# A change to a kernel

A Trainium2 kernel in Tile for eight cores. Each change is traced through the code before it is run; then its result is given, and at the end why.

## The inputs

From the reference program:

~~~python
kernel_name = 'mk_macaron_d1_jaxref_r8_1ec511'
~~~

The reference program's inputs, by name, type and shape, before any split over the cores:

~~~text
L0_attn_x: bfloat16 [2, 512, 512]
L0_attn_norm_w: bfloat16 [512]
L0_attn_in_proj_w: bfloat16 [18560, 512]
L0_attn_conv_w: bfloat16 [10240, 4]
L0_attn_conv_b: bfloat16 [10240]
L0_attn_dt_bias: bfloat16 [128]
L0_attn_A_log: bfloat16 [128]
L0_attn_Dp: bfloat16 [128]
L0_attn_gnorm_w: bfloat16 [8192]
L0_attn_out_proj_w: bfloat16 [512, 8192]
L0_ffn_A: bfloat16 [8, 16, 512]
L0_ffn_B: bfloat16 [8, 512, 16]
L0_ffn_Wr: bfloat16 [8, 512]
L0_ffn_br: bfloat16 [8]
~~~

## The kernel

This version passes the check below. Parts that the changes do not touch are left out, as marked.

~~~python
import ml_dtypes
import numpy as np
from concourse import bass, mybir
BF = mybir.dt.bfloat16
F16 = mybir.dt.float16
F32 = mybir.dt.float32
ACT = mybir.ActivationFunctionType
ALU = mybir.AluOpType
AX = mybir.AxisListType
GROUPS = [list(range(8))]
# ... lines 11 to 16 stand in the diff
        "L0_attn_x": (None, m, None),
        "L0_attn_dt_bias": (m,),
        "L0_attn_A_log": (m,),
        "L0_attn_Dp": (m,),
        "L0_attn_gnorm_w": (m,),
        "L0_attn_out_proj_w": (None, m),
    }
# ... lines 24 to 30 stand in the diff
    t["mask"] = (k[None, :] >= k[:, None]).astype(ml_dtypes.bfloat16)
    mv = np.zeros((128, 16, 128), np.float16)
    for p in range(2):
        for h in range(16):
            mv[p * 16 + h, h, :] = 1
    half = np.arange(64)
    mv[64:, :, :] = np.where((k // 2)[None, :] < half[:, None], NEG, 0.0).astype(np.float16)[:, None, :]
    t["mv"] = mv.reshape(128, 2048)
    st = np.zeros((128, 128), np.float16)
# ... lines 40 to 45 stand in the diff
    x_in = ins["L0_attn_x"]
    w_in = ins["L0_attn_in_proj_w"]
    w_out = ins["L0_attn_out_proj_w"]
    out = outs[0]
    tabs = {n: nc.inline_tensor(v, name=f"tab_{n}") for n, v in _tables().items()}
    with (
        tc.sbuf_pool(name="const", bufs=1) as cp,
        tc.tile_pool(name="dram", bufs=1, space=bass.MemoryType.DRAM) as dp,
        tc.psum_pool(name="psum", bufs=2) as pp,
    ):
        def ps_mm():
            return pp.tile([128, 512], F32, tag="mm", name="mm")
        def ps_tp(dt=BF, shape=(128, 1024)):
            return pp.tile(list(shape), dt, tag="tp", name="tp")
        def ps_q():
            return pp.tile([128, 512], F32, tag="q", name="q", bufs=4)
        early = tc.sbuf_pool(name="early", bufs=1)
        ep = early.__enter__()
        pid = nc.sync.partition_id()
        x0 = cp.tile([128, 512], BF, name="x0")
        nc.scalar.dma_start(out=x0[:], in_=x_in[:, :, :].rearrange("b t d -> (b t) d"))
        ident = cp.tile([128, 128], BF, name="ident")
        nc.scalar.dma_start(out=ident[:], in_=tabs["ident"][:, :])
        an = ep.tile([128, 512], BF, name="an")
        nc.scalar.dma_start(out=an[:], in_=ins["L0_ffn_A"][:, :, :].rearrange("h r d -> (h r) d"))
        nc.scalar.preload_act_table_set("natural_log_exp_and_others")
        wrn = ep.tile([8, 512], BF, name="wrn")
        nc.gpsimd.dma_start(out=wrn[:], in_=ins["L0_ffn_Wr"][:, :])
        br_b = cp.tile([128, 8], BF, name="br_b")
        nc.gpsimd.dma_start(out=br_b[:], in_=ins["L0_ffn_br"][:].partition_broadcast(128))
        nw = cp.tile([128, 4], F32, name="nw")
        nc.gpsimd.dma_start(out=nw[:], in_=ins["L0_attn_norm_w"][:].rearrange("(k p) -> p k", p=128))
        dtb = cp.tile([128, 16], F32, name="dtb")
        nc.gpsimd.dma_start(out=dtb[:], in_=ins["L0_attn_dt_bias"][:].partition_broadcast(128))
        alog = cp.tile([128, 16], F32, name="alog")
        nc.gpsimd.dma_start(out=alog[:], in_=ins["L0_attn_A_log"][:].partition_broadcast(128))
        wdn = ep.tile([16, 512], BF, name="wdn")
        nc.sync.dma_start(out=wdn[:], in_=w_in[bass.ds(pid * 16 + 18432, 16), :])
        bnat = ep.tile([128, 4, 8, 16], BF, name="bnat")
        wn = []
        for pr in range(9):
            t = ep.tile([128, 2, 512], BF, name=f"wn{pr}")
            if pr == 0:
                nc.sync.dma_start(out=t[:, 0], in_=w_in[bass.ds(pid * 128 + 16384, 128), :])
                nc.sync.dma_start(out=t[:, 1], in_=w_in[bass.ds(pid * 128 + 17408, 128), :])
            else:
                base = 8192 + (pr - 1) * 256 if pr < 5 else (pr - 5) * 256
                nc.sync.dma_start(
# ... lines 94 to 137 stand in the diff
        nc.vector.memset(eps2[:], EPS * EPS)
        one = cp.tile([128, 1], F32, name="one")
        nc.vector.memset(one[:], 1.0)
        onebf = cp.tile([128, 1], BF, name="onebf")
        nc.vector.memset(onebf[:], 1.0)
        ones = cp.tile([128, 128], F32, name="ones")
        nc.gpsimd.memset(ones[:], 1.0)
        onesb = cp.tile([128, 128], BF, name="onesb")
        nc.gpsimd.memset(onesb[:], 1.0)
# ... lines 147 to 153 stand in the diff
        def layernorm_stats(xt, p0, n):
            s6 = small([128, 6], "s6")
            mv2 = small([128, 2], "mv2")
            r = slice(p0, p0 + n)
            nc.vector.bn_stats(s6[r], xt[r])
            nc.vector.bn_aggr(mv2[r], s6[r])
            lnv = small([128, 1], "lnv")
            rstd = small([128, 1], "rstd")
            nc.scalar.activation(lnv[r], mv2[r, 1:2], ACT.Ln, bias=eps[r])
            nc.scalar.activation(rstd[r], lnv[r], ACT.Exp, scale=-0.5)
            return mv2, rstd
        awt = cp.tile([128, 4, 136], BF, name="awt")
        bf8 = cp.tile([128, 512], BF, name="bf8")
        def ffn(xt, p0, n, result):
            r = slice(p0, p0 + n)
            mv2, rstd = layernorm_stats(xt, p0, n)
            z = small([128, 512], "z", BF)
            nc.vector.tensor_scalar(
                out=z[r], in0=xt[r], scalar1=mv2[r, 0:1], scalar2=rstd[r], op0=ALU.subtract, op1=ALU.mult
            )
            yield
            tp = ps_tp()
            tv = tp[:, 0 : 4 * n].rearrange("p (k t) -> p k t", k=4)
            for k in range(4):
                nc.tensor.transpose(tv[:, k], z[r, k * 128 : (k + 1) * 128], ident[r, p0 : p0 + n])
            zt = small([128, 4, 128], "zt", BF)
            nc.vector.tensor_copy(zt[:, :, 0:n], tv)
            yield
            pl = ps_tp(F32, (128, 512))
# ... lines 183 to 185 left out
            nc.vector.tensor_tensor(out=lg[r], in0=pl[r, 128:136], in1=br_b[r], op=ALU.add)
            nmx = small([128, 1], "nmx")
            nc.vector.reduce_max(nmx[r], lg[r], axis=AX.X, negate=True)
            e = small([128, 8], "e")
            se = small([128, 1], "se")
            nc.scalar.activation(e[r], lg[r], ACT.Exp, bias=nmx[r], accum_out=se[r])
            rs = small([128, 1], "rs")
            nc.vector.reciprocal(rs[r], se[r])
            low = small([128, 128], "low", BF)
            nc.vector.scalar_tensor_tensor(
                out=low[r].rearrange("p (h r) -> p h r", h=8),
                in0=pl[r, 0:128].rearrange("p (h r) -> p h r", h=8),
                scalar=rs[r],
                in1=e[r].unsqueeze(2).to_broadcast([n, 8, 16]),
                op0=ALU.mult,
                op1=ALU.mult,
            )
            yield
            tp = ps_tp()
            nc.tensor.transpose(tp[:, 0:n], low[r], ident[r, p0 : p0 + n])
            lt = small([128, 128], "lt", BF)
            nc.vector.tensor_copy(lt[:, 0:n], tp[:, 0:n])
            yield
            po = ps_tp(F32, (128, 512))
            nc.tensor.matmul(po[r, :], lt[:, 0:n], bf8[:], start=True, stop=True)
            result.append(po)
        wT = cp.tile([128, 4, 2320], BF, tag="wT", name="wT")
        def w_dt():
            tp = pp.tile([128, 1024], BF, tag="q", name="wtp", bufs=4)
            for k in range(4):
                nc.tensor.transpose(tp[:, k * 16 : (k + 1) * 16], wdn[:, k * 128 : (k + 1) * 128], ident[0:16, 0:16])
            nc.scalar.copy(wT[:, :, 2304:2320], tp[:, 0:64].rearrange("p (k c) -> p k c", k=4))
        def w_pair(pr, act):
            tp = pp.tile([128, 1024], BF, tag="q", name="wtp", bufs=4)
            tv = tp[:].rearrange("p (k c) -> p k c", k=4)
            for jj in range(2):
                for k in range(4):
                    nc.tensor.transpose(
                        tv[:, k, jj * 128 : (jj + 1) * 128], wn[pr][:, jj, k * 128 : (k + 1) * 128], ident[:]
                    )
            (nc.scalar.copy if act else nc.vector.tensor_copy)(wT[:, :, pr * 256 : (pr + 1) * 256], tv)
        woT = cp.tile([128, 8, 512], BF, name="woT")
        def w_out_pair(kk):
            tp = pp.tile([128, 1024], BF, tag="q", name="wtp", bufs=4)
            for a in range(2):
                for q in range(4):
                    nc.tensor.transpose(
                        tp[:, a * 512 + q * 128 : a * 512 + (q + 1) * 128],
                        won[:, q, (kk + a) * 128 : (kk + a + 1) * 128],
                        ident[:],
                    )
            for a in range(2):
                nc.vector.tensor_scalar(
                    out=woT[:, kk + a],
                    in0=tp[:, a * 512 : (a + 1) * 512],
                    scalar1=gn[:, kk + a : kk + a + 1],
                    scalar2=None,
                    op0=ALU.mult,
                )
        got = []
        chain = ffn(x0, 0, 128, got)
        next(chain)
        next(chain)
        tp = ps_tp()
        tpv = tp[:, 0:544].rearrange("p (k c) -> p k c", k=4)
        for k in range(4):
            nc.tensor.transpose(tpv[:, k, 0:128], an[:, k * 128 : (k + 1) * 128], ident[:])
            nc.tensor.transpose(tpv[:, k, 128:136], wrn[:, k * 128 : (k + 1) * 128], ident[0:8, 0:8])
        nc.vector.tensor_copy(awt[:], tpv)
        next(chain)
        w_dt()
        w_pair(0, True)
        next(chain)
        tp = ps_tp()
        for q in range(4):
            nc.tensor.transpose(tp[:, q * 128 : (q + 1) * 128], bnat[:, q].rearrange("p h r -> p (h r)"), ident[:])
        nc.vector.tensor_scalar(out=bf8[:], in0=tp[:, 0:512], scalar1=8.0, scalar2=None, op0=ALU.mult)
        for _ in chain:
# ... lines 264 to 267 left out
        x1 = cp.tile([128, 512], F32, name="x1")
        nc.vector.tensor_tensor(out=x1[:], in0=po[:], in1=x0[:], op=ALU.add)
        s6 = small([128, 6], "s6")
        mv2 = small([128, 2], "mv2")
        nc.vector.bn_stats(s6[:], x1[:])
        nc.vector.bn_aggr(mv2[:], s6[:])
        lns = small([128, 1], "lns")
        s = small([128, 1], "s")
        nc.scalar.activation(lns[:], mv2[:, 1:2], ACT.Ln, scale=1.0 + EPS, bias=eps2[:])
        nc.scalar.activation(s[:], lns[:], ACT.Exp, scale=-0.5)
        lnv = small([128, 1], "lnv")
        rstd = small([128, 1], "rstd")
        nc.scalar.activation(lnv[:], mv2[:, 1:2], ACT.Ln, bias=eps[:])
        nc.scalar.activation(rstd[:], lnv[:], ACT.Exp, scale=-0.5)
        h = ep.tile([128, 512], BF, name="h")
        nc.vector.tensor_scalar(
            out=h[:], in0=x1[:], scalar1=mv2[:, 0:1], scalar2=s[:], op0=ALU.subtract, op1=ALU.mult
        )
        w_pair(3, True)
        tp = ps_tp()
        hmine = cp.tile([128, 4, 128], BF, name="hmine")
        for k in range(4):
            nc.tensor.transpose(tp[:, k * 128 : (k + 1) * 128], h[:, k * 128 : (k + 1) * 128], ident[:])
        for k in range(4):
            nc.vector.tensor_scalar(
                out=hmine[:, k], in0=tp[:, k * 128 : (k + 1) * 128], scalar1=nw[:, k : k + 1], scalar2=None, op0=ALU.mult
            )
        hT = cp.tile([128, 8, 4, 128], BF, tag="hT", name="hT")
        with tc.collective(replica_groups=GROUPS, shared_outs=[hT[:]], sems=1) as cc:
# ... lines 297 to 315 stand in the diff
            t = cp.tile([128, 16, 128], F16, name=f"mv{i}")
# ... lines 317 to 355 stand in the diff
        dec = cp.tile([128, 8, 16], F32, name="dec")
        e_d = dp.tile([8, 16, 128], BF, name="e_d")
        ipT = wp.tile([64, 8, 128], F16, name="ipT")
        def dt_chain():
            pd = ps_mm()
            for q in range(8):
                b, c = divmod(q, 4)
                for hh in range(2):
                    for k in range(4):
                        nc.tensor.matmul(
                            pd[hh * 64 : (hh + 1) * 64, q * 16 : (q + 1) * 16],
                            hT[:, 2 * c + hh, k, b * 64 : (b + 1) * 64],
                            wT[:, k, 2304:2320],
                            start=k == 0,
                            stop=k == 3,
                        )
            pdv = pd[:, 0:128].rearrange("p (q h) -> p q h", q=8)
            z = dtile("dz")
            nc.vector.tensor_tensor(out=z[:], in0=pdv, in1=dtb[:].unsqueeze(1).to_broadcast([128, 8, 16]), op=ALU.add)
            az = dtile("daz")
# ... lines 376 to 381 stand in the diff
            nc.vector.tensor_tensor(
                out=av[:], in0=dtv[:], in1=nega[:].unsqueeze(1).to_broadcast([128, 8, 16]), op=ALU.mult
            )
            nc.vector.tensor_scalar(out=av[:], in0=av[:], scalar1=-1.0, scalar2=A_FLOOR, op0=ALU.mult, op1=ALU.max)
            lndt = dtile("lndt")
            nc.vector.tensor_scalar(out=lndt[:], in0=dtv[:], scalar1=1e-18, scalar2=None, op0=ALU.max)
            nc.scalar.activation(lndt[:], lndt[:], ACT.Ln)
            yield
            pc = ps_tp(F32, (128, 512))
            avf = av[:].rearrange("p q h -> p (q h)")
# ... lines 392 to 397 stand in the diff
            nc.vector.tensor_tensor(out=jp[:], in0=lndt[:], in1=acs[:], op=ALU.subtract)
            pk = wp.tile([128, 8, 64], F16, name="pk")
            nc.vector.tensor_copy(pk[:, :, 0:16], jp[:])
            nc.vector.tensor_tensor(out=pk[:, :, 16:32], in0=jp[:], in1=pk[:, :, 0:16], op=ALU.subtract)
            nc.vector.tensor_copy(pk[:, :, 32:48], acs[:])
            nc.vector.tensor_tensor(out=pk[:, :, 48:64], in0=acs[:], in1=pk[:, :, 32:48], op=ALU.subtract)
            ei = dtile("ei", BF)
            nc.scalar.activation(ei[:], acs[:], ACT.Exp)
            nc.scalar.activation(dA[:], pcv[:, 1], ACT.Exp)
            nc.vector.tensor_tensor(out=dec[:], in0=jp[:], in1=pcv[:, 1], op=ALU.add)
            yield
            tpk = ps_tp(F16)
            for q in range(8):
                nc.tensor.transpose(tpk[0:64, q * 128 : (q + 1) * 128], pk[:, q, :], ident16[:])
            nc.scalar.copy(ipT[32:64], tpk[32:64, :].rearrange("p (q j) -> p q j", q=8))
            nc.vector.tensor_copy(st[0:32], tpk[0:32, :].rearrange("p (q j) -> p q j", q=8))
            nc.scalar.activation(dec[:], dec[:], ACT.Exp)
            tpe = ps_tp()
# ... lines 416 to 421 stand in the diff
            return hT[:, :, k, b * 64 : (b + 1) * 64]
        def in_proj(j, b):
            ps = ps_mm()
            for k in range(4):
                nc.tensor.matmul(
                    ps[:].rearrange("p (r t) -> p r t", r=8),
                    wT[:, k, j * 128 : (j + 1) * 128],
                    rhs_h(k, b),
                    start=k == 0,
# ... lines 431 to 481 stand in the diff
        def bc_stage(b):
            tp = ps_tp()
            for c in range(3):
                nc.tensor.transpose(tp[:, c * 128 : (c + 1) * 128], bcT[:, b, 0, c * 128 : (c + 1) * 128], ident[:])
            nc.vector.tensor_copy(btok[:, b], tp[:, 0:384].rearrange("p (c n) -> p c n", c=3))
            ps = ps_tp(F32, (128, 512))
            for c in range(4):
                sl = slice(c * 128, (c + 1) * 128)
                nc.tensor.matmul(ps[:, sl], bcT[:, b, 0, sl], bcT[:, b, 1, sl], start=True, stop=True)
            nc.vector.tensor_tensor(
                out=cbm[:, b],
                in0=ps[:].rearrange("p (c i) -> p c i", c=4),
# ... lines 494 to 501 stand in the diff
                sg[b][:, j].rearrange("p (t r i) -> p r t i", r=8, t=4),
                ps[:].rearrange("p (r t i) -> p r t i", r=8, t=4),
                ACT.Silu,
            )
        M = [[None] * 4, [None] * 4]
# ... lines 507 to 513 stand in the diff
                op=ALU.mult,
            )
# ... lines 516 to 523 stand in the diff
                M[b][c][:, n * 4 : (n + 1) * 4, :], ps[:].rearrange("p (h i) -> p h i", h=4), ACT.Exp
            )
        def mask_cb(b, c):
            m = M[b][c]
# ... lines 528 to 543 stand in the diff
            nc.gpsimd.tensor_tensor(
                out=hs[:],
                in0=hid[b][:, c].rearrange("p (h e) -> p h e", h=16),
                in1=dec[:, q].unsqueeze(2).to_broadcast([128, 16, 64]),
# ... lines 548 to 554 stand in the diff
                    out=t[:],
                    in0=prev[b][c][:].rearrange("p (h e) -> p h e", h=16),
                    in1=dA[:, q].unsqueeze(2).to_broadcast([128, 16, 64]),
                    op=ALU.mult,
                )
                tf = t[:].rearrange("p h e -> p (h e)")
            for n in range(2):
                sl = slice(n * 512, (n + 1) * 512)
                ps = ps_q()
                nc.tensor.matmul(ps[:], btok[:, b, c], hf[:, sl], start=True, stop=True)
                if c == 0:
                    nc.vector.tensor_copy(pv[:, sl], ps[:])
                else:
                    nc.vector.tensor_tensor(out=pv[:, sl], in0=ps[:], in1=tf[:, sl], op=ALU.add)
            prev[b][c + 1] = pv
        sq = {}
# ... lines 571 to 591 stand in the diff
            if j == 0:
                nc.tensor.matmul(pq[:, 0:4], zeros[:], zeros[:, 0:4], start=True, stop=False)
            for tt in range(4):
                nc.tensor.matmul(
                    pq[:, tt : tt + 1],
                    sq[b, j][:, tt * 128 : (tt + 1) * 128],
                    onesb[:, 0:1],
                    start=False,
                    stop=j == 7 and tt == 3,
                )
        def tok(t, j, tt):
            return t[:, j, tt * 128 : (tt + 1) * 128]
        def rms(pq):
            lr = small([128, 4], "lr")
            rr = small([128, 4], "rr")
            nc.scalar.activation(lr[:], pq[:, 0:4], ACT.Ln, scale=1.0 / 1024, bias=eps[:])
# ... lines 608 to 629 stand in the diff
            with tc.collective(replica_groups=GROUPS, shared_outs=[fin[r]], sems=1) as cc:
                (rs,) = cc.sems
                inc = cc.remote_dma_broadcast_einops(fin[r], fsend[r], remote_sem=rs, repeat="R p f -> S p R f")
                cc.wait_inc(rs, inc, acquire=[fin[r]])
            nc.sync.dma_start(out=out[b].rearrange("(r p) f -> p r f", p=64), in_=fin[r])
        parts = [(q, n) for q in range(8) for n in range(4)]
        def segs(k):
            for q, n in parts[:k]:
                seg_part(q, n)
# ... lines 639 to 719 stand in the diff
                    nc.tensor.matmul(acc[tt][:], tok(sg[1], j - 1, tt), woT[:, j - 1, :], start=j == 1, stop=False)
        pq = ps_tp(F32, (128, 512))
        for tt in range(4):
            nc.tensor.matmul(acc[tt][:], tok(sg[1], 7, tt), woT[:, 7, :], start=False, stop=True)
# ... lines 724 to 740 stand in the diff
~~~

## The check

Each version is built for the chip and then run in the instruction-level simulator with its race detector on. The run must end, and the outputs must be finite and agree with the reference within bounds. A version can fail by a data race, a semaphore race, a deadlock, NaN or inf, wrong values, a read of memory that it has not written, or a refusal by the build. The simulator fills memory that was never written with NaN and refuses most reads of bytes that still belong to an earlier tile. Tile gives a tile its slot at its first write; tiles of one tag take their slots in the order in which the code first writes them, while other ready work may be reordered; a deadlock over slots is found when the kernel is built.

## Change 1, to the kernel above

~~~diff
--- before.py
+++ after.py
@@ -11,6 +11,8 @@
 EPS = 1e-5
 NEG = -30000.0
 A_FLOOR = -75.0
+NRAW = 6
+NREP = 4
 def input_shard_spec():
     m = ("core_a", "core_b", "hbm")
     return {
@@ -24,7 +26,7 @@
 def _tables():
     t = {}
     t["ident"] = np.eye(128).astype(ml_dtypes.bfloat16)
-    t["idr"] = np.tile(np.eye(32), (4, 1)).astype(ml_dtypes.bfloat16)
+    t["idr"] = np.repeat(np.eye(32), 4, axis=0).astype(ml_dtypes.bfloat16)
     t["ident16"] = np.eye(128).astype(np.float16)
     k = np.arange(128)
     t["tri"] = (k[:, None] <= k[None, :]).astype(np.float32)
@@ -40,6 +42,10 @@
     st[32:64] = 1
     st[64:] = ((k // 2)[None, :] == half[:, None]).astype(np.float16)
     t["st"] = st
+    sel = np.zeros((128, 2, 32), np.float32)
+    for e in range(2):
+        sel[k, e, e * 16 + k % 16] = 1
+    t["sel"] = sel.reshape(128, 64).astype(ml_dtypes.bfloat16)
     return t
 def kernel(tc, ins, outs):
     nc = tc.nc
@@ -94,44 +100,25 @@
                     out=t[:], in_=w_in[bass.ds(pid * 1024 + base, 256), :].rearrange("(j p) d -> p j d", p=128)
                 )
             wn.append(t)
+            if pr == 4:
+                tri = cp.tile([128, 128], F32, name="tri")
+                nc.sync.dma_start(out=tri[:], in_=tabs["tri"][:, :])
+                ident16 = cp.tile([128, 128], F16, name="ident16")
+                nc.sync.dma_start(out=ident16[:], in_=tabs["ident16"][:, :])
+                st = cp.tile([128, 8, 128], F16, name="st")
+                sttab = ep.tile([128, 128], F16, name="sttab")
+                nc.sync.dma_start(out=sttab[:], in_=tabs["st"][:, :])
+                mvtab = cp.tile([64, 16, 128], F16, name="mvtab")
+                nc.sync.dma_start(out=mvtab[0:32], in_=tabs["mv"][0:32, :].rearrange("p (h i) -> p h i", h=16))
+                nc.sync.dma_start(out=mvtab[32:64], in_=tabs["mv"][0:32, :].rearrange("p (h i) -> p h i", h=16))
+                mktab = ep.tile([128, 128], F16, name="mktab")
+                nc.sync.dma_start(out=mktab[64:128], in_=tabs["mv"][64:128, 0:128])
             if pr == 0:
                 for q in range(4):
                     nc.sync.dma_start(
                         out=bnat[:, q],
                         in_=ins["L0_ffn_B"][:, q * 128 : (q + 1) * 128, :].rearrange("h p r -> p h r"),
                     )
-        won = ep.tile([128, 4, 1024], BF, name="won")
-        nc.sync.dma_start(out=won[:], in_=w_out[:, :].rearrange("(q p) k -> p q k", p=128))
-        gnb = ep.tile([128, 8], BF, name="gnb")
-        nc.sync.dma_start(out=gnb[:], in_=ins["L0_attn_gnorm_w"][:].rearrange("(k p) -> p k", p=128))
-        tri = cp.tile([128, 128], F32, name="tri")
-        nc.sync.dma_start(out=tri[:], in_=tabs["tri"][:, :])
-        ident16 = cp.tile([128, 128], F16, name="ident16")
-        nc.sync.dma_start(out=ident16[:], in_=tabs["ident16"][:, :])
-        st = cp.tile([128, 8, 128], F16, name="st")
-        sttab = ep.tile([128, 128], F16, name="sttab")
-        nc.sync.dma_start(out=sttab[:], in_=tabs["st"][:, :])
-        mvtab = cp.tile([64, 16, 128], F16, name="mvtab")
-        nc.sync.dma_start(out=mvtab[0:32], in_=tabs["mv"][0:32, :].rearrange("p (h i) -> p h i", h=16))
-        nc.sync.dma_start(out=mvtab[32:64], in_=tabs["mv"][0:32, :].rearrange("p (h i) -> p h i", h=16))
-        mktab = ep.tile([128, 128], F16, name="mktab")
-        nc.sync.dma_start(out=mktab[64:128], in_=tabs["mv"][64:128, 0:128])
-        cwb = cp.tile([128, 10, 5], BF, name="cwb")
-        for off, mul, j, n in ((0, 1024, 2, 8), (8192, 128, 0, 1), (9216, 128, 1, 1)):
-            nc.sync.dma_start(
-                out=cwb[:, j : j + n, 0:4],
-                in_=ins["L0_attn_conv_w"][bass.ds(pid * mul + off, n * 128), :].rearrange("(j p) i -> p j i", p=128),
-            )
-            nc.sync.dma_start(
-                out=cwb[:, j : j + n, 4],
-                in_=ins["L0_attn_conv_b"][bass.ds(pid * mul + off, n * 128)].rearrange("(j p) -> p j", p=128),
-            )
-        idr = cp.tile([128, 32], BF, name="idr")
-        nc.sync.dma_start(out=idr[:], in_=tabs["idr"][:, :])
-        mask = cp.tile([128, 128], BF, name="mask")
-        nc.sync.dma_start(out=mask[:], in_=tabs["mask"][:, :])
-        dpb = cp.tile([128, 16], BF, name="dpb")
-        nc.sync.dma_start(out=dpb[:], in_=ins["L0_attn_Dp"][:].partition_broadcast(128))
         eps = cp.tile([128, 1], F32, name="eps")
         nc.vector.memset(eps[:], EPS)
         eps2 = cp.tile([128, 1], F32, name="eps2")
@@ -147,7 +134,7 @@
         zeros = cp.tile([128, 128], BF, name="zeros")
         nc.gpsimd.memset(zeros[:], 0.0)
         E = mybir.EngineType
-        sched = tc.manual_schedule(engines={E.PE, E.Activation, E.DVE})
+        sched = tc.manual_schedule(engines={E.PE, E.Activation, E.DVE, E.SP})
         sched.__enter__()
         def small(shape, name, dt=F32):
             return cp.tile(shape, dt, tag=f"sm_{name}", name=name, bufs=1)
@@ -297,19 +284,57 @@
             (recv,) = cc.sems
             inc = cc.remote_dma_broadcast_einops(hT[:], hmine[:], remote_sem=recv, repeat="R p k t -> S p R k t")
             cc.wait_inc(recv, inc, acquire=[hT[:]])
-        res = cp.tile([128, 512], F32, name="res")
+        trigger = cc.last_trigger.ins
+        def after_gather(dma):
+            tc.add_manual_dep(
+                dma.ins,
+                trigger.name,
+                mybir.DependencyInfo(mybir.DependencyClass.Sync, mybir.DependencyReason.DATA),
+                reason="the gather goes first on the DMA engines",
+            )
+        won = cp.tile([128, 4, 1024], BF, tag="big", name="won")
+        after_gather(nc.sync.dma_start(out=won[:], in_=w_out[:, :].rearrange("(q p) k -> p q k", p=128)))
+        cwr = cp.tile([128, 40], BF, name="cwr")
+        cbb = cp.tile([128, 10], BF, name="cbb")
+        for off, mul, j, n in ((8192, 128, 0, 1), (9216, 128, 1, 1), (0, 1024, 2, 8)):
+            rows = bass.ds(pid * mul + off, n * 128)
+            after_gather(
+                nc.sync.dma_start(
+                    out=cwr[:, j * 4 : (j + n) * 4],
+                    in_=ins["L0_attn_conv_w"][rows, :].rearrange("(a c) i -> (c i) a", c=32),
+                )
+            )
+            after_gather(
+                nc.sync.dma_start(
+                    out=cbb[:, j : j + n], in_=ins["L0_attn_conv_b"][rows].rearrange("(j p) -> p j", p=128)
+                )
+            )
+        idr = cp.tile([128, 32], BF, name="idr")
+        after_gather(nc.sync.dma_start(out=idr[:], in_=tabs["idr"][:, :]))
+        mask = cp.tile([128, 128], BF, name="mask")
+        after_gather(nc.sync.dma_start(out=mask[:], in_=tabs["mask"][:, :]))
+        gnb = cp.tile([128, 8], BF, name="gnb")
+        after_gather(nc.sync.dma_start(out=gnb[:], in_=ins["L0_attn_gnorm_w"][:].rearrange("(k p) -> p k", p=128)))
+        dcb = cp.tile([128, 8], BF, name="dcb")
+        for hh in range(2):
+            after_gather(
+                nc.sync.dma_start(
+                    out=dcb[hh * 64 : (hh + 1) * 64, :],
+                    in_=ins["L0_attn_Dp"][:].rearrange("(j t) -> t j", t=2)[hh].partition_broadcast(64),
+                )
+            )
+        sel = cp.tile([128, 2, 32], BF, name="sel")
+        after_gather(nc.sync.dma_start(out=sel[:], in_=tabs["sel"][:, :].rearrange("p (e m) -> p e m", e=2)))
+        res = x1
+        u = ep.tile([128, 512], F32, name="u")
         nc.vector.tensor_scalar(
-            out=res[:], in0=x1[:], scalar1=mv2[:, 0:1], scalar2=rstd[:], op0=ALU.subtract, op1=ALU.mult
+            out=u[:], in0=x1[:], scalar1=mv2[:, 0:1], scalar2=rstd[:], op0=ALU.subtract, op1=ALU.mult
         )
-        nc.vector.tensor_tensor(out=res[:], in0=res[:], in1=x1[:], op=ALU.add)
+        nc.vector.tensor_tensor(out=res[:], in0=u[:], in1=x1[:], op=ALU.add)
         nega = cp.tile([128, 16], F32, name="nega")
         nc.scalar.activation(nega[:], alog[:], ACT.Exp)
         for pr in range(4, 9):
             w_pair(pr, pr % 2 == 0)
-        gn = cp.tile([128, 8], F32, name="gn")
-        nc.vector.tensor_copy(gn[:], gnb[:])
-        cb = cp.tile([128, 2], F32, name="cb")
-        nc.vector.tensor_copy(cb[:], cwb[:, 0:2, 4])
         nc.gpsimd.tensor_copy(st[:], sttab[:].unsqueeze(1).to_broadcast([128, 8, 128]))
         mvs = []
         for i in range(2):
@@ -317,39 +342,27 @@
             nc.gpsimd.tensor_copy(t[0:32], mvtab[0:32])
             nc.gpsimd.tensor_copy(t[64:128], mktab[64:128].unsqueeze(1).to_broadcast([64, 16, 128]))
             mvs.append(t)
-        cw8 = cp.tile([128, 8], BF, name="cw8")
-        nc.gpsimd.tensor_copy(cw8[:].rearrange("p (j i) -> p j i", j=2), cwb[:, 0:2, 0:4])
-        dg = cp.tile([128, 2, 4, 128], BF, name="dg")
+        dg = cp.tile([128, 40, 32], BF, name="dg")
         nc.gpsimd.tensor_tensor(
-            out=dg[:].rearrange("p j i m -> p (j i) m"),
-            in0=ident[:].unsqueeze(1).to_broadcast([128, 8, 128]),
-            in1=cw8[:].unsqueeze(2).to_broadcast([128, 8, 128]),
+            out=dg[:],
+            in0=idr[:].unsqueeze(1).to_broadcast([128, 40, 32]),
+            in1=cwr[:].unsqueeze(2).to_broadcast([128, 40, 32]),
             op=ALU.mult,
         )
-        dgs = cp.tile([128, 40, 32], BF, name="dgs")
-        nc.gpsimd.tensor_tensor(
-            out=dgs[:],
-            in0=idr[:].unsqueeze(1).to_broadcast([128, 40, 32]),
-            in1=cwb[:, 2:10, :].rearrange("p j i -> p (j i)").unsqueeze(2).to_broadcast([128, 40, 32]),
-            op=ALU.mult,
-        )
-        dI = cp.tile([128, 16, 128], BF, name="dI")
-        nc.gpsimd.tensor_tensor(
-            out=dI[:],
-            in0=ident[:].unsqueeze(1).to_broadcast([128, 16, 128]),
-            in1=dpb[:].unsqueeze(2).to_broadcast([128, 16, 128]),
-            op=ALU.mult,
-        )
-        for kk in range(0, 8, 2):
-            w_out_pair(kk)
+        cb = cp.tile([128, 10], F32, name="cb")
+        nc.gpsimd.tensor_copy(cb[:], cbb[:])
+        gn = cp.tile([128, 8], F32, name="gn")
+        nc.gpsimd.tensor_copy(gn[:], gnb[:])
+        dcol = cp.tile([128, 8], F32, name="dcol")
+        nc.gpsimd.tensor_copy(dcol[:], dcb[:])
         early.__exit__(None, None, None)
-        sched.__exit__(None, None, None)
-        sched = tc.manual_schedule(engines={E.PE, E.Activation})
-        sched.__enter__()
         late = tc.sbuf_pool(name="late", bufs=1, reuse_waits="tile")
         wp = late.__enter__()
-        rawp = tc.sbuf_pool(name="rawp", bufs=1, reuse_waits="tile")
-        rp = rawp.__enter__()
+        raws = []
+        for i in range(NRAW):
+            t = wp.tile([128, 515], BF, name=f"raw{i}")
+            nc.gpsimd.memset(t[:, 0:3], 0.0)
+            raws.append(t)
         def dtile(name, dt=F32):
             return wp.tile([128, 8, 16], dt, name=name)
         dA = cp.tile([128, 8, 16], F32, name="dA")
@@ -376,6 +389,7 @@
             nc.scalar.activation(az[:], z[:], ACT.Abs)
             nc.scalar.activation(az[:], az[:], ACT.Exp, scale=-1.0)
             nc.scalar.activation(az[:], az[:], ACT.Ln, bias=one[:])
+            yield
             dtv = dtile("dtv")
             nc.vector.scalar_tensor_tensor(out=dtv[:], in0=z[:], scalar=0.0, in1=az[:], op0=ALU.max, op1=ALU.add)
             av = dtile("av")
@@ -392,6 +406,7 @@
             nc.tensor.matmul(pc[:, 0:128], tri[:], avf, start=True, stop=True)
             nc.tensor.matmul(pc[:, 128:256], ones[:], avf, start=True, stop=True)
             pcv = pc[:, 0:256].rearrange("p (s q h) -> p s q h", s=2, q=8)
+            yield
             acs = dtile("acs")
             nc.vector.tensor_copy(acs[:], pcv[:, 0])
             jp = dtile("jp")
@@ -416,6 +431,7 @@
             for q in range(8):
                 nc.tensor.transpose(tpe[0:16, q * 128 : (q + 1) * 128], ei[:, q, :], ident[:])
             eT = wp.tile([16, 8, 128], BF, name="eT")
+            yield
             nc.vector.tensor_copy(eT[:], tpe[0:16, :].rearrange("p (q j) -> p q j", q=8))
             nc.sync.dma_start(out=e_d[:, :, :].rearrange("q h i -> h q i"), in_=eT[:])
         def rhs_h(k, b):
@@ -431,51 +447,36 @@
                     stop=k == 3,
                 )
             return ps
-        raws = {}
+        raw_d = {}
+        count = [0]
         def pre_conv(j, b):
             ps = in_proj(j, b)
-            raw = rp.tile([128, 515], BF, name=f"raw{j}_{b}")
-            nc.gpsimd.memset(raw[:, 0:3], 0.0)
+            raw = raws[count[0] % NRAW]
+            count[0] += 1
             nc.vector.tensor_copy(raw[:, 3:515], ps[:])
-            raws[j, b] = raw
-        def conv_bc(j, b):
+            d = dp.tile([32, 4, 515], BF, name=f"raw_d{j}_{b}")
+            nc.sync.dma_start(out=d[:, :, :].rearrange("c g t -> g c t"), in_=raw[:])
+            raw_d[j, b] = d
+        reps = {}
+        def load_rep(j, b):
+            d = raw_d[j, b][:, :, :]
+            t = wp.tile([128, 2060], BF, tag="rep", name="rep", bufs=NREP)
+            nc.sync.dma_start(
+                out=t[:, 0:2057], in_=bass.AP(d.tensor, d.offset, [[2060, 32], [1, 4], [1, 2057]])
+            )
+            reps[j, b] = t
+        def conv(j, b, dst):
             ps = ps_mm()
-            for i in range(4):
-                nc.tensor.matmul(ps[:], dg[:, j, i], raws[j, b][:, i : i + 512], start=i == 0, stop=i == 3)
-            nc.scalar.activation(bcT[:, b, j], ps[:], ACT.Silu, bias=cb[:, j : j + 1])
-        hidX = {}
-        def conv_hid(b, half):
-            banks = [ps_q() for _ in range(4)]
-            for jl in range(4):
-                j = half * 4 + jl
-                raw = raws[2 + j, b]
-                for i in range(5):
-                    for r in range(4):
-                        rows = slice(32 * r, 32 * r + 32)
-                        for c in range(4):
-                            nc.tensor.matmul(
-                                banks[r][32 * c : 32 * c + 32, jl * 128 : (jl + 1) * 128],
-                                dgs[rows, j * 5 + i, :],
-                                raw[rows, c * 128 + i : c * 128 + i + 128] if i < 4 else onesb[rows, :],
-                                start=i == 0,
-                                stop=i == 4,
-                            )
-            t = wp.tile([128, 4, 4, 128], BF, tag="hidX", name="hidX", bufs=2)
-            for r in range(4):
-                nc.scalar.activation(t[:, r], banks[r][:].rearrange("p (j i) -> p j i", j=4), ACT.Silu)
-            hidX[b, half] = t
-        def hid_tok(b, half):
-            for jj in range(2):
-                tp = ps_tp()
-                for a in range(2):
-                    for r in range(4):
-                        o = (a * 4 + r) * 128
-                        nc.tensor.transpose(tp[:, o : o + 128], hidX[b, half][:, r, jj * 2 + a, :], ident[:])
-                j = half * 4 + jj * 2
-                nc.vector.tensor_copy(
-                    hid[b][:, :, j * 128 : (j + 2) * 128].rearrange("p c (s e) -> p s c e", e=32),
-                    tp[:].rearrange("p (s c e) -> p s c e", c=4, e=32),
-                )
+            t = reps[j, b]
+            for g in range(4):
+                nc.tensor.matmul(
+                    ps[g * 32 : (g + 1) * 32, :],
+                    dg[:, j * 4 + g, :],
+                    t[:, g * 515 : g * 515 + 512],
+                    start=True,
+                    stop=True,
+                )
+            nc.scalar.activation(dst, ps[:], ACT.Silu, bias=cb[:, j : j + 1])
         bcT = cp.tile([128, 2, 2, 512], BF, name="bcT")
         btok = cp.tile([128, 2, 3, 128], BF, name="btok")
         cbm = cp.tile([128, 2, 4, 128], BF, name="cbm")
@@ -494,8 +495,16 @@
                 in1=mask[:].unsqueeze(1).to_broadcast([128, 4, 128]),
                 op=ALU.mult,
             )
+        hidT = [cp.tile([128, 512], BF, name=f"hidT{j}") for j in range(8)]
         hid = [cp.tile([128, 4, 1024], BF, name=f"hid{b}") for b in range(2)]
         sg = [cp.tile([128, 8, 512], BF, name=f"sg{b}") for b in range(2)]
+        def hid_tok(j, b):
+            tp = ps_tp()
+            for c in range(4):
+                nc.tensor.transpose(tp[:, c * 128 : (c + 1) * 128], hidT[j][:, c * 128 : (c + 1) * 128], ident[:])
+            nc.vector.tensor_copy(
+                hid[b][:, :, j * 128 : (j + 1) * 128], tp[:, 0:512].rearrange("p (c n) -> p c n", c=4)
+            )
         def gate(j, b):
             ps = in_proj(10 + j, b)
             nc.scalar.activation(
@@ -507,7 +516,7 @@
         Cs = [[None] * 4, [None] * 4]
         prev = [[None] * 4, [None] * 4]
         def seg_rows(q):
-            (nc.gpsimd if q % 2 and q > 1 else nc.vector).tensor_tensor(
+            nc.vector.tensor_tensor(
                 out=mvs[q % 2][32:64],
                 in0=mvtab[32:64],
                 in1=ipT[32:64, q].unsqueeze(1).to_broadcast([32, 16, 128]),
@@ -516,8 +525,11 @@
         def seg_part(q, n):
             b, c = divmod(q, 4)
             if n == 0:
-                seg_rows(q)
-                M[b][c] = wp.tile([128, 16, 128], BF, tag="M", name="M", bufs=8)
+                if q % 4 == 0:
+                    seg_rows(q)
+                if c < 3:
+                    seg_rows(q + 1)
+                M[b][c] = wp.tile([128, 16, 128], BF, tag="M", name="M", bufs=4)
             ps = ps_q()
             nc.tensor.matmul(ps[:], st[:, q, :], mvs[q % 2][:, n * 4 : (n + 1) * 4, :], start=True, stop=True)
             nc.scalar.activation(
@@ -528,16 +540,18 @@
             nc.vector.tensor_tensor(
                 out=m[:], in0=m[:], in1=cbm[:, b, c].unsqueeze(1).to_broadcast([128, 16, 128]), op=ALU.mult
             )
+        def scaled_c_load(b, c):
+            e = wp.tile([128, 16, 128], BF, tag="E", name="E", bufs=3)
+            nc.sync.dma_start(out=e[:], in_=e_d[4 * b + c].partition_broadcast(128))
+            Cs[b][c] = e
         def scaled_c(b, c):
-            e = xp.tile([128, 16, 128], BF, tag="E", name="E", bufs=3)
-            nc.sync.dma_start(out=e[:], in_=e_d[4 * b + c].partition_broadcast(128))
+            e = Cs[b][c]
             nc.vector.tensor_tensor(
                 out=e[:],
                 in0=e[:],
                 in1=bcT[:, b, 1, c * 128 : (c + 1) * 128].unsqueeze(1).to_broadcast([128, 16, 128]),
                 op=ALU.mult,
             )
-            Cs[b][c] = e
         def state(b, c):
             q = 4 * b + c
             hs = wp.tile([128, 16, 64], BF, tag="hs", name="hs", bufs=2)
@@ -548,7 +562,7 @@
                 op=ALU.mult,
             )
             hf = hs[:].rearrange("p h e -> p (h e)")
-            pv = wp.tile([128, 1024], BF, tag="prev", name="prev", bufs=4)
+            pv = wp.tile([128, 1024], BF, tag="prev", name="prev", bufs=3)
             if c > 0:
                 t = wp.tile([128, 16, 64], BF, tag="pvt", name="pvt", bufs=1)
                 nc.gpsimd.tensor_tensor(
@@ -571,21 +585,25 @@
         def ymix(b, j):
             y = ps_q()
             for c in range(4):
-                for kind in range(3 if c else 2):
+                for kind in range(2 if c else 1):
                     for hh in range(2):
                         hd = 2 * j + hh
                         o = y[hh * 64 : (hh + 1) * 64, c * 128 : (c + 1) * 128]
                         cols = slice(hd * 64, (hd + 1) * 64)
-                        lhs = prev[b][c][:, cols] if kind == 2 else hid[b][:, c, cols]
-                        rhs = (M[b][c], dI, Cs[b][c])[kind]
-                        nc.tensor.matmul(o, lhs, rhs[:, hd, :], start=kind == 0, stop=kind == (2 if c else 1))
+                        lhs = prev[b][c][:, cols] if kind else hid[b][:, c, cols]
+                        rhs = (M[b][c], Cs[b][c])[kind]
+                        nc.tensor.matmul(o, lhs, rhs[:, hd, :], start=kind == 0, stop=kind == (1 if c else 0))
+            yd = wp.tile([128, 512], BF, tag="yd", name="yd", bufs=2)
+            nc.vector.scalar_tensor_tensor(
+                out=yd[:], in0=hidT[j][:], scalar=dcol[:, j : j + 1], in1=y[:], op0=ALU.mult, op1=ALU.add
+            )
             nc.vector.tensor_tensor(
                 out=sg[b][:, j].rearrange("p (t r i) -> p t r i", r=8, t=4),
-                in0=y[:].rearrange("p (r t i) -> p t r i", r=8, t=4),
+                in0=yd[:].rearrange("p (r t i) -> p t r i", r=8, t=4),
                 in1=sg[b][:, j].rearrange("p (t r i) -> p t r i", r=8, t=4),
                 op=ALU.mult,
             )
-            t = xp.tile([128, 512], BF, tag="sq", name="sq", bufs=8)
+            t = wp.tile([128, 512], BF, tag="sq", name="sq", bufs=3)
             nc.scalar.activation(t[:], sg[b][:, j], ACT.Square)
             sq[b, j] = t
         def sumsq(b, j, pq):
@@ -608,22 +626,25 @@
             nc.scalar.activation(rr[:], lr[:], ACT.Exp, scale=-0.5)
             return rr
         def exchange(b, send):
-            rb = rall[b * 64 : (b + 1) * 64]
+            rb = rall[:, b]
             with tc.collective(replica_groups=GROUPS, shared_outs=[rb], sems=1) as cc:
                 (rs,) = cc.sems
                 inc = cc.remote_dma_broadcast_einops(
-                    rb, send[:], remote_sem=rs, rearrange="R (S i) t f -> S (t i) R f"
+                    rb, send, remote_sem=rs, rearrange="R (S i) t f -> S (R i) t f"
                 )
                 cc.wait_inc(rs, inc, acquire=[rb])
-        x2 = cp.tile([128, 512], F32, name="x2")
+        x2 = res
         fsend = cp.tile([128, 512], BF, name="fsend")
         def final(b):
             r = slice(b * 64, (b + 1) * 64)
-            t1 = xp.tile([128, 4, 512], BF, tag="t1", name="t1", bufs=1)
-            nc.vector.tensor_tensor(out=t1[r], in0=rall[r, 0:4], in1=rall[r, 4:8], op=ALU.add)
-            nc.vector.tensor_tensor(out=t1[r, 0:2], in0=t1[r, 0:2], in1=t1[r, 2:4], op=ALU.add)
-            nc.vector.tensor_tensor(out=x2[r], in0=t1[r, 0], in1=t1[r, 1], op=ALU.add)
-            nc.vector.tensor_tensor(out=x2[r], in0=x2[r], in1=res[r], op=ALU.add)
+            ps = ps_tp(F32, (128, 512))
+            for g in range(2):
+                for e in range(2):
+                    o = b * 64 + g * 32
+                    nc.tensor.matmul(
+                        ps[o : o + 32, :], sel[:, e, :], rall[:, b, 2 * g + e, :], start=e == 0, stop=e == 1
+                    )
+            nc.vector.tensor_tensor(out=x2[r], in0=ps[r, :], in1=res[r], op=ALU.add)
             got = []
             yield from ffn(x2, b * 64, 64, got)
             nc.vector.tensor_tensor(out=fsend[r], in0=got[0][r, :], in1=x2[r], op=ALU.add)
@@ -639,81 +660,94 @@
             del parts[:k]
         dtc = dt_chain()
         next(dtc)
-        for b in range(2):
-            for j in range(2):
-                pre_conv(j, b)
+        pre_conv(0, 0)
         next(dtc)
-        for j in range(2):
-            pre_conv(2 + j, 0)
+        pre_conv(1, 0)
+        pre_conv(0, 1)
+        next(dtc)
+        next(dtc)
+        pre_conv(1, 1)
+        pre_conv(2, 0)
+        load_rep(0, 0)
+        next(dtc)
+        pre_conv(3, 0)
+        load_rep(1, 0)
         for _ in dtc:
             pass
-        pre_conv(4, 0)
-        for j in range(3, 8):
+        parts = parts[:16]
+        for j in range(2, 8):
+            segs(3)
             pre_conv(2 + j, 0)
-            segs(2)
+            if j < 4:
+                load_rep(j - 2, 1)
+        conv(0, 0, bcT[:, 0, 0])
+        conv(1, 0, bcT[:, 0, 1])
+        load_rep(2, 0)
+        load_rep(3, 0)
+        bc_stage(0)
+        conv(0, 1, bcT[:, 1, 0])
+        conv(1, 1, bcT[:, 1, 1])
+        load_rep(4, 0)
+        load_rep(5, 0)
+        bc_stage(1)
         for j in range(8):
+            conv(2 + j, 0, hidT[j][:])
+            if j < 4:
+                load_rep(6 + j, 0)
             pre_conv(2 + j, 1)
-            segs(2)
-        segs(32)
-        for j in range(2):
-            conv_bc(j, 0)
-        bc_stage(0)
-        conv_hid(0, 0)
-        for j in range(2):
-            conv_bc(j, 1)
-        hid_tok(0, 0)
-        bc_stage(1)
-        conv_hid(0, 1)
-        for c in range(4):
-            mask_cb(0, c)
-        gate(0, 0)
-        gate(1, 0)
-        hid_tok(0, 1)
-        conv_hid(1, 0)
-        gate(2, 0)
-        gate(3, 0)
-        hid_tok(1, 0)
-        conv_hid(1, 1)
-        gate(4, 0)
-        gate(5, 0)
-        hid_tok(1, 1)
-        rawp.__exit__(None, None, None)
-        xpool = tc.sbuf_pool(name="xpool", bufs=1, reuse_waits="tile")
-        xp = xpool.__enter__()
+            hid_tok(j, 0)
+            if j % 2 == 0:
+                mask_cb(0, j // 2)
+        for c in range(1, 4):
+            scaled_c_load(0, c)
+        for j in range(4):
+            load_rep(2 + j, 1)
         for c in range(3):
             state(0, c)
-        for c in range(1, 4):
-            scaled_c(0, c)
+            gate(2 * c, 0)
+            gate(2 * c + 1, 0)
+            scaled_c(0, c + 1)
         gate(6, 0)
         gate(7, 0)
-        pq = ps_tp(F32, (128, 512))
+        pq = ps_q()
+        for kk in range(0, 8, 2):
+            w_out_pair(kk)
         for j in range(8):
+            ymix(0, j)
+            conv(2 + j, 1, hidT[j][:])
+            if j < 4:
+                load_rep(6 + j, 1)
             gate(j, 1)
-            ymix(0, j)
+            hid_tok(j, 1)
             if j:
                 sumsq(0, j - 1, pq)
-        rall = cp.tile([128, 8, 512], BF, tag="wT", name="rall")
+        rall = cp.tile([128, 2, 4, 512], BF, tag="wT", name="rall")
         fin = cp.tile([128, 8, 512], BF, tag="hT", name="fin")
-        for c in range(4):
-            mask_cb(1, c)
         sumsq(0, 7, pq)
+        nc.scalar.preload_act_table_set("natural_log_exp_and_others")
         rr = rms(pq)
-        send = xp.tile([128, 4, 512], BF, tag="send", name="send", bufs=1)
+        send = wp.tile([128, 2060], BF, tag="rep", name="send", bufs=NREP)
+        sendv = send[:, 0:2048].rearrange("p (t f) -> p t f", t=4)
+        parts = [(q, n) for q in range(4, 8) for n in range(4)]
         for tt in range(4):
             ps = ps_mm()
             for j in range(8):
                 nc.tensor.matmul(ps[:], tok(sg[0], j, tt), woT[:, j, :], start=j == 0, stop=j == 7)
+            segs(4)
             if tt < 3:
                 state(1, tt)
-            nc.scalar.activation(send[:, tt], ps[:], ACT.Copy, scale=rr[:, tt : tt + 1])
-        exchange(0, send)
+            nc.scalar.activation(sendv[:, tt], ps[:], ACT.Copy, scale=rr[:, tt : tt + 1])
+            mask_cb(1, tt)
+        exchange(0, sendv)
+        for c in range(1, 4):
+            scaled_c_load(1, c)
         for c in range(1, 4):
             scaled_c(1, c)
         fin0 = final(0)
         acc = [ps_mm(), ps_mm(), ps_q(), ps_q()]
         for j in range(8):
             ymix(1, j)
-            if 2 <= j < 7:
+            if 3 <= j < 8:
                 next(fin0, None)
             if j > 0:
                 for tt in range(4):
@@ -724,17 +758,17 @@
         for j in range(8):
             sumsq(1, j, pq)
         rr = rms(pq)
-        send = xp.tile([128, 4, 512], BF, tag="send", name="send", bufs=1)
+        send = wp.tile([128, 2060], BF, tag="rep", name="send", bufs=NREP)
+        sendv = send[:, 0:2048].rearrange("p (t f) -> p t f", t=4)
         for tt in range(4):
             if tt % 2:
                 nc.vector.tensor_scalar(
-                    out=send[:, tt], in0=acc[tt][:], scalar1=rr[:, tt : tt + 1], scalar2=None, op0=ALU.mult
+                    out=sendv[:, tt], in0=acc[tt][:], scalar1=rr[:, tt : tt + 1], scalar2=None, op0=ALU.mult
                 )
             else:
-                nc.scalar.activation(send[:, tt], acc[tt][:], ACT.Copy, scale=rr[:, tt : tt + 1])
-        exchange(1, send)
+                nc.scalar.activation(sendv[:, tt], acc[tt][:], ACT.Copy, scale=rr[:, tt : tt + 1])
+        exchange(1, sendv)
         for _ in final(1):
             pass
         sched.__exit__(None, None, None)
-        xpool.__exit__(None, None, None)
         late.__exit__(None, None, None)
~~~

### Trace

1. The diff, hunk by hunk.
 - `NRAW = 6` and `NREP = 4` are new. `idr` becomes a row-repeated identity, and a table `sel` [128, 2, 32] is added.
 - Table loads move into the `wn` loop at `pr == 4`. The loads of `won`, conv weights, `mask`, `gnb` and `Dp` move behind the gather with `after_gather`.
 - The manual schedule now covers PE, Activation, DVE and SP from there to the end. `res` aliases `x1`, and `u` is new in `early`.
 - `dg` becomes [128, 40, 32]. `dgs`, `dI` and `cw8` go. `dcol` and `cb` [128, 10] appear.
 - `rawp` becomes six fixed tiles `raws`. Conv goes through DRAM `raw_d` and tag `rep` (4 slots).
 - `dt_chain` gets more yields.
 - `hidT` is added. M goes from 8 slots to 4, `prev` from 4 to 3, and `sq` from 8 to 3. `E` stays at 3, and `yd` has 2.
 - `exchange`, `rall` and `final` are reshaped. The main sequence is reordered.

2. Are the replicated loads in bounds and correctly laid out? `d` is [32, 4, 515], so c steps 2060 and the total is 65920. The pattern `[[2060, 32], [1, 4], [1, 2057]]` ends at 31*2060 + 3 + 2056 = 65919, the last element. Partition c*4+i holds elements shifted by i. `t[:, g * 515 : g * 515 + 512]` at g=3 ends at 2057, exactly what is loaded. `cwr` uses `"(a c) i -> (c i) a"`, so partition c*4+i holds tap i of channel a*32+c, and `idr[p, p//4]` sends it to output c. The conv arithmetic holds.

3. Raw tiles: is the WAR chain sound? `raws[count % 6]` is rewritten by DVE in columns 3:515 only, after the DMA that read it six calls earlier. Tile tracks that access, and the memset columns 0:3 are kept. This closes on `nc.sync.dma_start(out=d[...], in_=raw[:])`, which precedes in code the seventh copy.

4. Tag `rep`, 4 slots. Loads run (0,0), (1,0), (0,1), (1,1). Convs (0,0) and (1,0) come before `load_rep(2, 0)`, and convs (0,1) and (1,1) before `load_rep(4, 0)`. In the j loop, `conv(2 + j, 0)` precedes `load_rep(6 + j, 0)`, which at j=0 takes the slot of (2,0). `load_rep(2..5, 1)` follow convs 6 to 9. In the `ymix(0, j)` loop, conv(2+j,1) precedes load (6+j,1). The `send` tiles come after all convs. Every release precedes the reuse in code order.

5. Tags M, prev and E. `segs(3)` six times covers the 16 parts of b=0, so M[0][0..3] fill four slots. M[1][0] is first written by `segs(4)` at tt=0, after `ymix(0, 7)`. `prev` has three tiles per b, and `state(1, 0)` follows `ymix(0, 7)`. `E` has three per b, and `scaled_c_load(1, c)` follows too. In `seg_part`, `seg_rows(q + 1)` at q=1 rewrites `mvs[0]` after the q=0 matmuls. None of these waits on later code.

6. PSUM: mm 2, tp 2 and q 4 make eight banks. `pq = ps_q()` of b=0 is first written in `sumsq(0, 0)`, and leaves three banks for `y`. In b=1, `acc` holds two mm and two q banks, leaving two q for `y` and both tp for `final`. The single PSUM operand rule stated in the Trainium skill's "PSUM — Partial Sum Buffer" is respected: `yd` takes `in1=y[:]` from PSUM and `hidT[j]` from SBUF.

7. Tag `sq`, 3 slots: does each consumer precede the third next writer? For b=0, `ymix(0, j)` writes `sq[0, j]`, and `sumsq(0, j - 1, pq)` reads the previous one in the same trip. At most two are alive, so three suffice.

8. For b=1 the loop is `for j in range(8): ymix(1, j)`, then `next(fin0, None)` for 3 <= j < 8, then the `acc` matmuls on j-1. No `sumsq` stands in the printed loop. It stands after it: `pq = ps_tp(F32, (128, 512))`, the j=7 `acc` matmuls, then `for j in range(8): sumsq(1, j, pq)`. Those matmuls read `sq[b, j][:, tt * 128 : ...]`, so all eight tiles of b=1 must be alive together. The old `bufs=8` served exactly that. By hand:
 - j=0, 1, 2: the squares of (1,0), (1,1), (1,2) take the three slots, freed by b=0's `sumsq`.
 - j=3: `nc.scalar.activation(t[:], sg[b][:, j], ACT.Square)` needs the slot of `sq[1, 0]`. Its release needs the PE matmuls of `sumsq(1, 0)`.

9. Could PE reach `sumsq(1, 0)` while Activation waits? PE is under `manual_schedule`, so `sumsq(1, 0)` stays behind the `acc` matmuls for j=7. Those need `sg[1][:, 7]` from DVE. At j=3, `next(fin0, None)` follows `ymix(1, 3)`: `final` runs `layernorm_stats`, whose `nc.scalar.activation(lnv[r], ...)` and Exp follow the stuck Square in Activation's manual order. DVE then issues the `z` tensor_scalar with `scalar2=rstd[r]`, and waits. DVE is also manual, so the multiplies of `ymix(1, 4)` to `ymix(1, 7)` sit behind `z`. Hence `sg[1][:, 4..7]` never come, PE stops in the `acc` matmuls, and `sumsq(1, 0)` is never reached. The cycle is Activation (Square 3), PE (`sumsq(1, 0)`), DVE (`z`), Activation. A different engine timing does not open it, since all three orders are fixed.

10. Remaining places. `rall` takes the `wT` slot, and the last `wT` reader, `gate(7, 1)`, stands before the first exchange. `sel` adds rows R*16+i into e*16+i, and `final` places t = 2g+e at b*64 + g*32, matching `(R i)`. `x2 = res` is updated in place element by element. `dcb` is loaded in two halves of 64 partitions before `dcol` copies it. The SBUF total cannot be formed from the printed lines. No earlier refusal shows.

11. Weighing: the layout changes trace clean. The `sq` reduction from 8 to 3 meets a group of eight simultaneously live tiles, with the consumers after the loop in fixed engine orders. That is certain on every schedule, and a slot deadlock is found when the kernel is built, before any values exist. The forecast is a deadlock over the `sq` slots, at the fourth Square of b=1.

Verdict before the run: it deadlocks (chance of passing: 4 in 100).

### Result

The version deadlocked.

~~~text
concourse.bass_interp.DeadlockException: Deadlock detected!
Tile sq_1675 (needed by I-1676, InstActivation from kernel.py::607) is waiting for a slot of tag 'sq' (without tag= or offset=, a tile's tag is its name) of pool 'late' (bufs=3); all of that tag's slots are held by sq_1607, sq_1627, sq_1651.
If the tiles on a line above must be live at the same time, raise bufs= for their tag or give some of them another tag.
Core 0, ins I-1689, InstActivation from kernel.py::149 deadlocked waiting for instruction I-1676, InstActivation from kernel.py::607 to start in instruction I-1689
Core 0, ins I-1690, InstActivation from kernel.py::150 deadlocked waiting for instruction I-1689, InstActivation from kernel.py::149 to complete in instruction I-1690
Core 0, ins I-1692, InstTensorScalarPtr from kernel.py::158 deadlocked waiting for instruction I-1690, InstActivation from kernel.py::150 to complete in instruction I-1692
Core 0, ins I-1713, InstTensorScalarPtr from kernel.py::597 deadlocked waiting for instruction I-1692, InstTensorScalarPtr from kernel.py::158 to start in instruction I-1713
Core 0, ins I-1714, InstTensorTensor from kernel.py::600 deadlocked waiting for instruction I-1713, InstTensorScalarPtr from kernel.py::597 to complete in instruction I-1714
Core 0, ins I-1716, InstActivation from kernel.py::607 deadlocked waiting for instruction I-1714, InstTensorTensor from kernel.py::600 to complete in instruction I-1716
Core 0, ins I-1716, InstActivation from kernel.py::607 deadlocked waiting for instruction I-1676, InstActivation from kernel.py::607 to start in instruction I-1716
Core 0, ins I-1716, InstActivation from kernel.py::607 deadlocked waiting for instruction I-1690, InstActivation from kernel.py::150 to start in instruction I-1716
Core 0, ins I-1718, InstMatmult from kernel.py::165 deadlocked waiting for instruction I-1692, InstTensorScalarPtr from kernel.py::158 to complete in instruction I-1718
Core 0, ins I-1719, InstMatmult from kernels/tile_own_0d
~~~

## Trying a fix

Steps 8 and 9 found it: `sq_1675` is the fourth Square of b=1, its three holders wait for `sumsq(1, j, pq)` after the loop. Each read must move into the loop, as for b=0, with `pq` made earlier; `bufs=8` would spend unverified SBUF.

~~~diff
--- before.py
+++ after.py
@@ -746,4 +746,5 @@
         fin0 = final(0)
         acc = [ps_mm(), ps_mm(), ps_q(), ps_q()]
+        pq = ps_tp(F32, (128, 512))
         for j in range(8):
             ymix(1, j)
@@ -753,9 +754,8 @@
                 for tt in range(4):
                     nc.tensor.matmul(acc[tt][:], tok(sg[1], j - 1, tt), woT[:, j - 1, :], start=j == 1, stop=False)
-        pq = ps_tp(F32, (128, 512))
+                sumsq(1, j - 1, pq)
         for tt in range(4):
             nc.tensor.matmul(acc[tt][:], tok(sg[1], 7, tt), woT[:, 7, :], start=False, stop=True)
-        for j in range(8):
-            sumsq(1, j, pq)
+        sumsq(1, 7, pq)
         rr = rms(pq)
         send = wp.tile([128, 2060], BF, tag="rep", name="send", bufs=NREP)
~~~

At most two squares of b=1 are then alive, so three slots suffice. The new risk is PSUM: `pq` holds one `tp` bank from j=1 on, so `final(0)` cycles through the other. Each of its `tp` tiles is read out before the next is written, in every engine's order, so one bank serves. SBUF use does not grow. A second fault behind the deadlock, in the reshaped exchange or the DRAM convolution, remains possible. Chance of passing: 85 in 100.

The patched version passed the check.

The run confirms that the patched order builds and passes in the simulator; it was not run on a chip. The patch cures the fault and keeps `bufs=3`. It gives up one of the two `tp` banks that `final(0)` could alternate between. "Each read must move into the loop" is too strong: the patch itself keeps `sumsq(1, 7, pq)` after it. The change's other hunks were tested only together.

## Why change 1 failed

The deciding rule, from the message and the code: a write that waits for a slot deadlocks when the releases of that tag's slots stand, in the fixed engine orders, behind work that waits for that write. Three slots with late consumers would not block alone; PE must also be kept from the first consumer. Before the change, `bufs=8` gave every square of b=1 its own slot.

On a chip. The build stops while the instructions are being ordered, so no program exists and nothing reaches a chip.

The trace in hindsight. The forecast was right, by the right cause. Steps 8 and 9 decide it, and the cycle through Activation, DVE and `z` holds.

Step 9 is false in one place: "PE stops in the `acc` matmuls". At j=4 `next(fin0, None)` puts the transposes of `z` before that trip's `acc` matmuls, and PE waits there first.

Step 8 also goes too far with "all eight tiles of b=1 must be alive together", and step 11 repeats it. No `acc` matmul reads a square, and `sumsq(1, 0)` reads only the first, so without the Ln and Exp of `final` behind that Square, PE could reach `sumsq(1, 0)` and release a slot.

Step 10 left the SBUF total open; the patched version, with the same SBUF tiles, passes the build. The runs showed no second fault.

To carry over. When a change lowers `bufs` of a tag, count for every loop using it how many tiles are written before the last consumer of the first tile in the fixed engine orders. Where that is more than `bufs`, ask whether the last consumers of all the tiles that hold the slots wait, through any engine, for the write that lacks a slot or for work behind it; if all of them do, it is a deadlock. Check each loop separately: here b=0 consumed one trip later, b=1 only after all eight.
